# A change to a kernel

A Trainium2 kernel in raw Bass for eight cores. Each change is traced through the code before it is run; then its result is given, and at the end why.

## The inputs

From the reference program:

~~~python
kernel_name = 'mk_perceiver_d2_seqx_r8_d35dc0'
~~~

The reference program's inputs, by name, type and shape, before any split over the cores:

~~~text
x: float32 [4, 128, 128]
ctx_1024: float32 [4, 2048, 128]
mask_BxS2_bf1: bool [4, 2048]
L0_xattn_ln_x_g: float32 [128]
L0_xattn_ln_x_b: float32 [128]
L0_xattn_ln_l_g: float32 [128]
L0_xattn_ln_l_b: float32 [128]
L0_xattn_qn_g: float32 [64]
L0_xattn_kn_g: float32 [64]
L0_xattn_Wq: float32 [128, 1024]
L0_xattn_Wkv: float32 [128, 2048]
L0_xattn_Wout: float32 [1024, 128]
L0_xattn_bout: float32 [128]
L0_attn_Wq: float32 [128, 1024]
L0_attn_bq: float32 [1024]
L0_attn_Wk: float32 [128, 1024]
L0_attn_bk: float32 [1024]
L0_attn_Wv: float32 [128, 1024]
L0_attn_bv: float32 [1024]
L0_attn_Wo: float32 [1024, 128]
L0_attn_bo: float32 [128]
L0_attn_W1: float32 [128, 512]
L0_attn_b1: float32 [512]
L0_attn_W2: float32 [512, 128]
L0_attn_b2: float32 [128]
L0_attn_g1: float32 [128]
L0_attn_be1: float32 [128]
L0_attn_g2: float32 [128]
L0_attn_be2: float32 [128]
L0_ffn_Wqkv: float32 [6, 128, 3072]
L0_ffn_q_scale: float32 [6, 64]
L0_ffn_k_scale: float32 [6, 64]
L0_ffn_Wo: float32 [6, 1024, 128]
L0_ffn_ln_g: float32 [6, 128]
L0_ffn_ln_b: float32 [6, 128]
L0_ffn_W1: float32 [6, 128, 682]
L0_ffn_b1: float32 [6, 682]
L0_ffn_W2: float32 [6, 341, 128]
L0_ffn_b2: float32 [6, 128]
L1_xattn_Wq_c: float32 [128, 128]
L1_xattn_bq_c: float32 [128]
L1_xattn_Wk_s: float32 [128, 128]
L1_xattn_bk_s: float32 [128]
L1_xattn_Wv_s: float32 [128, 128]
L1_xattn_bv_s: float32 [128]
L1_xattn_Wq_s: float32 [128, 128]
L1_xattn_bq_s: float32 [128]
L1_xattn_Wk_c: float32 [128, 128]
L1_xattn_bk_c: float32 [128]
L1_xattn_Wv_c: float32 [128, 128]
L1_xattn_bv_c: float32 [128]
L1_xattn_Wg: float32 [128, 256]
L1_xattn_bg: float32 [128]
L1_attn_Wq: float32 [128, 128]
L1_attn_Wk: float32 [128, 128]
L1_attn_Wv: float32 [128, 128]
L1_attn_Wc: float32 [128, 128]
L1_attn_Ltri: float32 [16, 8, 8]
L1_ffn_router_w: float32 [8, 128]
L1_ffn_router_bias: float32 [8]
L1_ffn_sw1: float32 [128, 256]
L1_ffn_sw3: float32 [128, 256]
L1_ffn_sw2: float32 [256, 128]
L1_ffn_ew1: float32 [8, 128, 128]
L1_ffn_ew2: float32 [8, 128, 128]
~~~

## The kernel

This version passes the check below. Parts that the changes do not touch are left out, as marked.

~~~python
from contextlib import ExitStack
import concourse.bass as bass
import numpy as np
from concourse import mybir
from concourse.alu_op_type import AluOpType as ALU
F32 = mybir.dt.float32
BF16 = mybir.dt.bfloat16
F16 = mybir.dt.float16
U8 = mybir.dt.uint8
U32 = mybir.dt.uint32
ACT = mybir.ActivationFunctionType
AX = mybir.AxisListType
P = 128
# ... lines 14 to 16 left out
N = B * P
D = 128
H = 16
DH = 64
INNER = H * DH
PAIRS = INNER // P
CTX = 2048
# ... lines 24 to 28 left out
        self.eng, self.sem, self.done = eng, sem, 0
    def link(self, ins):
        ins.then_inc(self.sem, 1)
        self.done += 1
        self.eng.wait_ge(self.sem, self.done)
# ... lines 34 to 46 left out
    def sb(self, name, shape, dt=F32):
        return self.ctx.enter_context(self.nc.sbuf_tensor(f"{self.name}_{name}", shape, dt))
    def ps(self, name, shape, dt=F32):
        return self.ctx.enter_context(self.nc.psum_tensor(f"{self.name}_{name}", shape, dt))
    def sem(self, name):
        return self.nc.alloc_semaphore(f"{self.name}_{name}")
class Norm:
# ... lines 54 to 58 left out
    def vector(self, eng, own, src, dst, count, part=None):
        nc = self.nc
        first, end = part or (0, self.tiles)
        for t in range(first, end):
            last = nc.vector.bn_stats(self.stat[:, t, :], src[:, t, :])
        own.link(last)
        for t in range(first, end):
            last = nc.vector.bn_aggr(self.mv[:, t, :], self.stat[:, t, :])
        own.link(last)
        nc.vector.tensor_scalar(self.var[:, first:end], self.mv[:, first:end, 1], 1e-5, None, ALU.add).then_inc(self.var_ready, 1)
        eng.wait_ge(self.rstd_ready, count)
        for t in range(first, end):
            last = nc.vector.tensor_scalar(dst[:, t, :], src[:, t, :], self.mv[:, t, 0:1], self.rstd[:, t:t + 1],
                                           ALU.subtract, ALU.mult)
        return last
    def pool(self, eng, count, part=None):
        first, end = part or (0, self.tiles)
        eng.wait_ge(self.var_ready, count)
        self.nc.gpsimd.tensor_tensor(self.rstd[:, first:end], self.var[:, first:end], self.mhalf[:, 0:end - first], ALU.pow).then_inc(self.rstd_ready, 1)
# ... lines 78 to 94 left out
class TransformerWeights:
    FF = int(D * 4 * 2 / 3)
    FT = (FF + P - 1) // P
    LOADS, CONSTANTS = 8, 3
    def __init__(self, s):
# ... lines 100 to 102 left out
        self.tables, self.band, self.shift = s.sb("lt_tables", [P, 4, DH]), s.sb("lt_band", [P, P]), s.sb("lt_shift", [P, P])
# ... lines 104 to 107 left out
    def load_constants(self, sp, io):
        sp.dma_start(self.tables[:].rearrange("p a n -> p (a n)"), io["rotary"]).then_inc(self.const_in, 16)
        sp.dma_start(self.band[:], io["band"]).then_inc(self.const_in, 16)
        sp.dma_start(self.shift[:], io["shift"]).then_inc(self.const_in, 16)
# ... lines 112 to 131 left out
        self.before = s.sb("ca_before", [P, P])
# ... lines 133 to 160 left out
class ContextSide:
    def __init__(self, s):
        self.raw = s.sb("ctx_raw", [P, CT, D])
        self.k_T, self.q_T = s.sb("ctx_k_T", [P, CTX]), s.sb("ctx_q_T", [P, 2, P])
# ... lines 165 to 172 left out
def latent_cross_attention(nc, io, g):
    KT = CT + 1
    KEYS = KT * P
    NT = KT + 1
    LAG = 3
# ... lines 178 to 183 stand in the diff
    EARLY = 2
    GROUPS = [range(a, min(a + 4, KT)) for a in range(0, KT, 4)]
    NG = len(GROUPS)
# ... lines 187 to 192 stand in the diff
        w_kv = s.sb("w_kv", [P, 2 * INNER])
        w_out = s.sb("w_out", [P, PAIRS, D])
        cols = s.sb("cols", [P, 8])
# ... lines 196 to 206 left out
        xn_T = s.sb("xn_T", [P, KEYS])
        maskb = s.sb("maskb", [P, CTX], U8)
        pen = s.sb("pen", [P, KEYS])
        ss, root, inv, rn = (s.sb(n, [P, 2, H]) for n in ("ss", "root", "inv", "rn"))
        err = s.sb("err", [P, H])
        keys = s.sb("keys", [P, KT, PAIRS, P])
        queries = s.sb("queries", [P, PAIRS, P])
        keys_b = keys[:].bitcast(BF16).rearrange("p t c (k a) -> p t c k a", a=2)
        queries_b = queries[:].bitcast(BF16).rearrange("p c (k a) -> p c k a", a=2)
# ... lines 216 to 219 left out
        p_T = s.sb("p_T", [P, RING, 2, 2, BANK], F16)
        unused = w_q[:].bitcast(BF16)[:, 0:2 * BANK].rearrange("p (e n) -> p e n", e=2)
        sq = prob[:].rearrange("p r e n -> p (r e n)")[:, 0:2 * INNER].rearrange("p (a n) -> p a n", a=2)
# ... lines 223 to 230 stand in the diff
        x_halves = s.sb("x_halves", [P, KT, 2, D + 2], F16)
        flat_xn = xn_T[:]
        att_T = flat_xn[:, 0:INNER].rearrange("p (c q) -> p c q", q=P)
        bound, over = s.sb("bound", [P, 2, D + 1]), s.sb("over", [P, D])
        bounds = keys[:, 0, :, :].rearrange("p c k -> p (c k)")[:, 0:4 * (D + 1)].rearrange("p (a d) -> p a d", a=4)
# ... lines 236 to 238 left out
        bank = s.ps("bank", [P, 8, BANK])
# ... lines 240 to 246 left out
        pen_ready = s.sem("pen_ready")
        proj_ready, sq_ready, ss_ready, root_ready, inv_ready, rn_ready, kn_ready = (s.sem(n) for n in
            ("proj_ready", "sq_ready", "ss_ready", "root_ready", "inv_ready", "rn_ready", "kn_ready"))
# ... lines 250 to 257 stand in the diff
            ("summed", "rsum_ready", "o_even", "o_odd", "o_turned", "oT_ready", "v_ready", "att_ready"))
        latn_ready, latT_turned, latT_ready = s.sem("latn_ready"), s.sem("latT_turned"), s.sem("latT_ready")
        y_ready, x_ready = s.sem("y_ready"), s.sem("x_ready")
        mask_dram = io["mask_BxS2_bf1"]
        x_res, ident = g["x_res"], g["ident"]
        block = ctx.enter_context(nc.Block())
        def rough_banks(p, c):
            first = 2 * (c % 3) if p == 0 else 4
            return first, first + 1
        def sim_banks(u):
            return 2 * (u % 2), 2 * (u % 2) + 1
        def half(e):
            return slice(e * DH, (e + 1) * DH)
        def masked_until(p, c):
            return 2 * (p * NG + c + 1)
# ... lines 273 to 277 left out
        def _(sp):
            for c in range(4):
                tiles = slice(4 * c, 4 * c + 4)
                sp.dma_start(ctx_raw[:, tiles, :], context(slice(0, 1))[:, tiles, :]).then_inc(ctx_in[c], 16)
            sp.dma_start(w_q[:], io["L0_xattn_Wq"]).then_inc(w_q_in, 16)
            sp.dma_start(w_kv[:, 0:INNER], io["L0_xattn_Wkv"][:, 0:INNER]).then_inc(w_k_in, 16)
            for j, n in enumerate(("qn_g", "kn_g")):
                gain_in = io["L0_xattn_" + n]
                for half in range(2):
                    sp.dma_start(cols[half * DH:(half + 1) * DH, 5 + j:6 + j], gain_in.rearrange("(p a) -> p a", a=1)).then_inc(gains_in, 16)
                sp.dma_start(gain_rows[:, j, :], row(gain_in)).then_inc(gains_in, 16)
            sp.dma_start(maskb[:], mask(slice(0, 1))).then_inc(mask_in, 16)
            sp.dma_start(w_kv[:, INNER:], io["L0_xattn_Wkv"][:, INNER:]).then_inc(w_in, 16)
# ... lines 291 to 297 stand in the diff
        AFFINE_LOADS = 8
        @block.gpsimd
        def _(pool):
# ... lines 301 to 305 left out
                nc.gpsimd.tensor_tensor(xn[:, t, :], xn[:, t, :], own_rows[:, 1, :], ALU.add).then_inc(xn_ready, 1)
            nc.gpsimd.memset(pen[:, CTX:KEYS], 0.0)
            latent = slice(CT, CT + 1)
# ... lines 309 to 317 stand in the diff
                        k = (t - 1) % 2
                        pool.wait_ge(inv_ready, t)
                        own.link(nc.gpsimd.tensor_tensor(err[:], inv[:, k, :], inv[:, k, :], ALU.mult))
# ... lines 321 to 326 stand in the diff
                    if 2 <= t < CT + 2:
                        affine_tokens(t - 2)
                nc.gpsimd.tensor_tensor(xn[:, CT, :], lat[:, 0, :], over[:], ALU.mult).then_inc(xn_ready, 1)
# ... lines 330 to 333 left out
                for u in range(UNITS):
                    n = len(GROUPS[u % NG]) * P
# ... lines 336 to 339 left out
        def _(pe):
            def project(b, t):
                if t >= LAG:
                    pe.wait_ge(kn_ready, b * NT + (t - LAG + 1))
# ... lines 344 to 350 left out
                keys = xn_T[:, tile * P:(tile + 1) * P]
                for c in range(2):
                    w = w_q[:, c * BANK:(c + 1) * BANK] if t == 0 else w_kv[:, c * BANK:(c + 1) * BANK]
                    mm = nc.tensor.matmul(bank[:, 2 * (t % LAG) + c, :], keys, w, start=True, stop=True)
                mm.then_inc(proj_ready, 1)
            def turn(b, t):
                pe.wait_ge(kn_ready, b * NT + (t + 1))
                if t == 0:
                    pe.wait_ge(xnT_ready, 5)
                for half in range(2):
                    if t >= 1:
                        pe.wait_ge(kept, 2 * t - 1 + half)
                    for c in range(PAIRS // 2):
                        k = half * (PAIRS // 2) + c
                        mm = nc.tensor.transpose(bank[:, 6 + half, c * P:(c + 1) * P], kn[:, t % 2, k * P:(k + 1) * P], ident[:])
                    mm.then_inc(kn_turned, 1)
            def rough_score(p, c):
                tiles, n = slice(GROUPS[c][0], GROUPS[c][-1] + 1), len(GROUPS[c]) * P
                if p == 0:
                    pe.wait_ge(kept, 2 * (GROUPS[c][-1] + 2))
                    if c < 3:
                        pe.wait_ge(kn_ready, NT - LAG + 1 + c)
                    else:
                        pe.wait_ge(masked, masked_until(0, c - 3))
# ... lines 375 to 381 stand in the diff
                    mm = nc.tensor.matmul(bank[:, rough_banks(p, c)[e], 0:n].rearrange("p (t k) -> p t k", k=P), queries_b[half(e), p, :, 1],
                                          keys_b[half(e), tiles, p, :, 1], start=True, stop=True)
                mm.then_inc(rough_ready, 1)
            def turn_shift(p):
                pe.wait_ge(shift_ready, p + 1)
                nc.tensor.transpose(bank[:, 4, 0:P], shift[:], ident[:]).then_inc(shift_turned, 1)
# ... lines 388 to 407 stand in the diff
                if c >= 2:
                    pe.wait_ge(xnT_ready, c)
                for j in range(4):
                    mm = nc.tensor.transpose(bank[:, 6 + c % 2, j * P:(j + 1) * P], z[:, 4 * c + j, :], ident[:])
                mm.then_inc(zT_ready, 1)
            def gather(u):
                p, c = u // NG, u % NG
# ... lines 415 to 428 left out
            def turn_gathered(p):
                pe.wait_ge(o_even, p + 1)
                pe.wait_ge(o_odd, p + 1)
                if p + 2 < PAIRS:
                    pe.wait_ge(masked, masked_until(p + 2, NG - 1))
# ... lines 434 to 436 left out
            def value(p):
                pe.wait_ge(oT_ready, p + 1)
                for e in range(2):
                    h = 2 * p + e
                    mm = nc.tensor.matmul(bank[half(e), 5, 2 * P:3 * P], w_kv[:, INNER + h * DH:INNER + (h + 1) * DH], o_T[:, e, :],
                                          start=True, stop=True)
                mm.then_inc(v_ready, 1)
            def put_out(pairs):
                pe.wait_ge(att_ready, pairs[-1] + 1)
                for c in pairs:
                    mm = nc.tensor.matmul(bank[:, 3, 0:P], att_T[:, c, :], w_out[:, c, :], start=(c == 0), stop=(c == PAIRS - 1))
                if pairs[-1] == PAIRS - 1:
# ... lines 449 to 455 stand in the diff
                mm = nc.tensor.transpose(bank[:, 5, t * P:(t + 1) * P], lat_n[:, t, :], ident[:])
            mm.then_inc(latT_turned, 1)
            def batch(b):
                for t in range(EARLY, NT + LAG):
                    if t < NT:
# ... lines 461 to 471 stand in the diff
                    p, c = u // NG, u % NG
                    maxima = MAXIMA_AT.get(c, ()) if p + 1 < PAIRS else ()
                    score(p, c)
                    if maxima:
                        rough_score(p + 1, maxima[0])
# ... lines 477 to 484 left out
                    if len(maxima) > 1:
                        rough_score(p + 1, maxima[1])
# ... lines 487 to 492 left out
            for c in range(4):
                turn_context(c)
                stay_warm(WARM[c + 1])
# ... lines 496 to 499 left out
        def _(act):
# ... lines 501 to 506 left out
            def square(b, t):
                act.wait_ge(proj_ready, b * NT + (t + 1))
                if t >= 2:
                    act.wait_ge(ss_ready, b * NT + (t - 1))
                src = bank[:, 2 * (t % LAG):2 * (t % LAG) + 2, :].rearrange("p a n -> p (a n)")
                nc.scalar.activation(sq[:, t % 2, :], src, ACT.Square, scale=DH ** -0.5).then_inc(sq_ready, 1)
            def square_root(b, t):
                act.wait_ge(ss_ready, b * NT + (t + 1))
                nc.scalar.activation(root[:, t % 2, :], ss[:, t % 2, :], ACT.Sqrt).then_inc(root_ready, 1)
            def keep_turned(b, t):
                for h in range(2):
                    act.wait_ge(kn_turned, 2 * t + 1 + h)
                    four = slice(4 * h, 4 * h + 4)
                    if t == 0:
                        act.wait_ge(gain_ready, 1)
                        nc.scalar.activation(queries[:, four, :].rearrange("p c k -> p (c k)"), bank[:, 6 + h, :], ACT.Copy,
                                             scale=cols[:, 4:5]).then_inc(kept, 1)
                    else:
# ... lines 525 to 531 stand in the diff
                act.wait_ge(sim_ready, u + 1)
                if u >= RING:
                    act.wait_ge(low_even, u - RING + 1)
                    act.wait_ge(low_odd, u - RING + 1)
                nc.scalar.activation(prob[:, u % RING, :, 0:n], bank[:, first:first + 2, 0:n], ACT.Exp, bias=exp_bias, scale=unit).then_inc(exp_ready, 1)
            def keep_prob(u):
                n = len(GROUPS[u % NG]) * P
# ... lines 539 to 541 left out
                nc.scalar.copy(p_T[:, u % RING, 0, :, 0:n], prob[:, u % RING, :, 0:n]).then_inc(p_high, 1)
# ... lines 543 to 554 left out
            nc.scalar.copy(xn_T[:, CTX:KEYS], lat_T[:, 0, :]).then_inc(xnT_ready, 1)
# ... lines 556 to 559 left out
            def batch(b):
                for t in range(NT + LAG):
                    if t < NT:
                        square(b, t)
                    if 1 <= t <= NT:
                        square_root(b, t - 1)
                    if t == NT:
                        preload(ACT.Exp)
                    if t >= LAG:
                        keep_turned(b, t - LAG)
# ... lines 570 to 579 stand in the diff
                    exponent(u)
                    keep_prob(u)
                    if c == BEHIND - 1 and p > 0:
# ... lines 583 to 593 left out
        def _(dve):
            own = Chain(dve, dve_own)
            def statistics(src, tiles, at=0):
                for t in tiles:
                    last = nc.vector.bn_stats(stat[:, at + t, :], src[:, t, :])
                own.link(last)
                for t in tiles:
                    last = nc.vector.bn_aggr(mv[:, at + t, :], stat[:, at + t, :])
                own.link(last)
                every = slice(at + tiles[0], at + tiles[-1] + 1)
                nc.vector.tensor_scalar(ve[:, every], mv[:, every, 1], 1e-5, None, ALU.add).then_inc(var_ready, 1)
            def standardise(src, dst, tiles, rstd_count, signal=None, at=0):
                dve.wait_ge(rstd_ready, rstd_count)
                for t in tiles:
                    last = nc.vector.tensor_scalar(dst[:, t, :], src[:, t, :], mv[:, at + t, 0:1], rstd[:, at + t:at + t + 1],
                                                   ALU.subtract, ALU.mult)
                    if signal:
                        last.then_inc(signal, 1)
                return last
# ... lines 613 to 620 stand in the diff
            def normalise(b, t):
                dve.wait_ge(rn_ready, b * NT + (t + 1))
                if t >= 2:
                    dve.wait_ge(kn_turned, 2 * (t - 1))
                src = bank[:, 2 * (t % LAG):2 * (t % LAG) + 2, :].rearrange("p a (h e) -> p (a h) e", e=DH)
                nc.vector.tensor_tensor(kn[:, t % 2, :].rearrange("p (h e) -> p h e", e=DH), src,
                                        rn[:, t % 2, :].unsqueeze(2).to_broadcast([P, H, DH]), ALU.mult).then_inc(kn_ready, 1)
            def weigh_gains():
                dve.wait_ge(gains_in, 16 * GAIN_LOADS)
                own.link(nc.vector.tensor_tensor(gain_rows[:, 0, :], gain_rows[:, 0, :], gain_rows[:, 1, :], ALU.mult))
                nc.vector.tensor_reduce(gain[:, 2:3], gain_rows[:, 0, :], AX.X, ALU.max)
                own.link(nc.vector.tensor_reduce(gain[:, 3:4], gain_rows[:, 0, :], AX.X, ALU.min, negate=True))
# ... lines 633 to 640 left out
            def mask_part(p, c):
                lo, n = c * BANK, len(GROUPS[c]) * P
                dve.wait_ge(rough_ready, p * NG + c + 1)
                for e in range(2):
                    if p + c > 0:
                        dve.wait_ge(masked, masked_until(p, c) - 3 + e)
                    nc.vector.tensor_tensor_reduce(out=unused[:, e, 0:n], in0=bank[:, rough_banks(p, c)[e], 0:n], in1=pen[:, lo:lo + n], scale=1.0,
                                                   scalar=-3e38, op0=ALU.add, op1=ALU.max, accum_out=mx[:, e, c:c + 1]).then_inc(masked, 1)
            def row_max(p):
                dve.wait_ge(masked, masked_until(p, NG - 1))
                if p == 0:
# ... lines 652 to 658 stand in the diff
                nc.vector.tensor_tensor(p_T[:, u % RING, 1, 0, 0:n], prob[:, u % RING, 0, 0:n], p_T[:, u % RING, 0, 0, 0:n],
                                        ALU.subtract).then_inc(low_even, 1)
            def normalise_gathered(p):
                dve.wait_ge(summed, NG * (p + 1))
# ... lines 663 to 670 left out
            def affine():
                dve.wait_ge(affine_in, 16 * AFFINE_LOADS)
                own.link(nc.vector.tensor_tensor(lat[:], lat_n[:], rows[:, 2:3, :].to_broadcast([P, B, D]), ALU.mult))
                nc.vector.tensor_tensor(lat[:], lat[:], rows[:, 3:4, :].to_broadcast([P, B, D]), ALU.add)
            def bound_tokens():
# ... lines 676 to 681 left out
                nc.vector.tensor_tensor(own_rows[:], rows[:, 0:2, :], over[:].unsqueeze(1).to_broadcast([P, 2, D]), ALU.mult).then_inc(over_ready, 1)
# ... lines 683 to 687 left out
            def attention(b):
                for t in range(NT + LAG):
                    if 2 <= t <= NT + 1:
                        normalise(b, t - 2)
                    if 1 <= t <= NT:
                        invert(b, t - 1)
                    if t == 2:
                        dve.wait_ge(mask_in, 16)
                        nc.vector.tensor_scalar(pen[:, 0:CTX].rearrange("a (t p) -> a t p", p=P), maskb[:].rearrange("a (p t) -> a t p", p=P),
# ... lines 697 to 704 stand in the diff
                    p, c = u // NG, u % NG
                    if c == 0 and p > 1:
                        attend(p - 2)
                    if p + 1 < PAIRS:
                        for k in MAXIMA_AT.get(c, ()):
                            mask_part(p + 1, k)
# ... lines 711 to 723 left out
            statistics(x_res, range(B), at=CT)
            measure(0)
            own.link(standardise(x_res, lat, range(B), 1, at=CT))
            statistics(lat, range(B), at=CT)
            measure(1)
            standardise(lat, lat_n, range(B), 3, at=CT).then_inc(latn_ready, 1)
# ... lines 730 to 740 left out
def linear_attention(nc, io, g):
# ... lines 742 to 744 left out
    PH = PAIRS // HALVES
    GROUPS = [range(0, 3), range(3, 6), range(6, PAIRS)]
    K_BANK, V_BANK, Q_BANK, SUM_BANK, MEET_BANK, TURN_BANK = 0, 2, 4, 0, 3, 6
    WARM = (8, 4, 4)
    WO_BANK, XT_BANK, F_BANK, Y_BANK, WARM_BANK = 0, 1, 2, 6, 7
    with ExitStack() as ctx:
# ... lines 751 to 765 left out
        bank = s.ps("bank", [P, 8, BANK])
# ... lines 767 to 775 left out
        x_res, ident = g["x_res"], g["ident"]
        block = ctx.enter_context(nc.Block())
        def part(i):
            return slice(i * BANK, (i + 1) * BANK)
# ... lines 780 to 782 left out
        def kept(n, e):
# ... lines 784 to 799 left out
        def _(pe):
            def stay_warm(n):
                for _ in range(n):
                    nc.tensor.matmul(bank[:, WARM_BANK, 0:P], ident[:], ident[:], start=True, stop=True)
            stay_warm(WARM[0])
# ... lines 805 to 825 left out
            stay_warm(WARM[1])
# ... lines 827 to 846 left out
            stay_warm(WARM[2])
# ... lines 848 to 857 left out
        def _(act):
# ... lines 859 to 863 left out
            nc.scalar.copy(src_T[:], bank[:, K_BANK, 0:P]).then_inc(srcT_ready, 1)
# ... lines 865 to 868 left out
            for i in range(HALVES):
                act.wait_ge(q_proj, i + 1)
                for c in range(PH):
                    p = i * PH + c
                    last = nc.scalar.activation(q_neg[:, p, :], bank[:, Q_BANK + i, c * P:(c + 1) * P], ACT.Relu, bias=col_nq[:, p:p + 1], scale=-1.0)
                mark = own.mark(last)
                for c in range(PH):
                    p = i * PH + c
                    last = nc.scalar.activation(q_pos[:, p, :], bank[:, Q_BANK + i, c * P:(c + 1) * P], ACT.Relu, bias=w.col_q[:, p:p + 1])
                last.then_inc(qpos_ready, 1)
                own.until(mark)
                half = slice(i * PH, (i + 1) * PH)
                nc.scalar.activation(q_exp[:, half, :], q_neg[:, half, :], ACT.Exp, scale=-1.0).then_inc(qexp_ready, 1)
            act.wait_ge(ones_ready, 1)
            for n in range(len(GROUPS)):
                act.wait_ge(kv_made, n + 1)
                nc.scalar.copy(kept(n, 1), sums(n, 1)).then_inc(kv_second, 1)
            nc.scalar.activation(warm[:], ident[:, 0:1], ACT.Gelu)
            act.wait_ge(o_turned, 1)
            nc.scalar.copy(o_T[:, 0:PH, :].rearrange("p c q -> p (c q)"), bank[:, TURN_BANK, :]).then_inc(oT_first, 1)
            act.wait_ge(x1_turned, 1)
            nc.scalar.copy(x1_T[:], bank[:, XT_BANK, 0:P]).then_inc(x1T_ready, 1)
# ... lines 891 to 894 left out
        def _(dve):
# ... lines 896 to 914 left out
            for i in range(HALVES):
                dve.wait_ge(qpos_ready, i + 1)
                dve.wait_ge(qexp_ready, i + 1)
                half = slice(i * PH, (i + 1) * PH)
                nc.vector.tensor_tensor(q_phi[:, half, :], q_pos[:, half, :], q_exp[:, half, :], ALU.add).then_inc(qphi_ready, 1)
            dve.wait_ge(ones_ready, 1)
            for n in range(len(GROUPS)):
                dve.wait_ge(kv_made, n + 1)
                nc.vector.tensor_copy(kept(n, 0), sums(n, 0)).then_inc(kv_first, 1)
            for n, pairs in enumerate(GROUPS):
# ... lines 925 to 930 left out
                nc.vector.tensor_tensor(o_tok[:, pairs[0] * P:(pairs[0] + m) * P].rearrange("p (h n) -> p h n", n=DH), num[:, :, 0:DH],
                                        den[:, heads].unsqueeze(2).to_broadcast([P, 2 * m, DH]), ALU.mult).then_inc(o_ready, 1)
# ... lines 933 to 946 left out
def local_transformer(nc, io, g):
# ... lines 948 to 950 left out
    FF = int(D * 4 * 2 / 3)
# ... lines 952 to 955 left out
    GROUPS = 2
    PG = PAIRS // GROUPS
    UNITS = 2 * GROUPS
    WG = PG * P
    STEPS = 2 * GROUPS
    KEYS, QUERIES = (0, 2), (1, 3)
# ... lines 962 to 965 left out
    OUT_BANK, OUT_TURN_BANK = ((0, 1), (2, 3)), (5, 6)
# ... lines 967 to 969 left out
    with ExitStack() as ctx:
# ... lines 971 to 973 left out
        tables, band, shift = w.tables, w.band, w.shift
# ... lines 975 to 986 left out
        mx = s.sb("mx", [P, UNITS, PG])
# ... lines 988 to 992 left out
        bank = s.ps("bank", [P, 8, BANK])
        small = [bank[:, SMALL_BANK[grp], 0:8 * HG].rearrange("p (a s h) -> p a s h", a=4, h=HG) for grp in range(GROUPS)]
        (dve_own, pool_own, zeros_ready, bf_ready, rot_ready, xc_ready, xT_made, xsT_ready, proj_ready, sq_ready, raw_ready,
         ss_ready, root_ready, rn_ready, key_ready, query_ready, v_made, v_ready) = (s.sem(n) for n in (
# ... lines 997 to 1005 left out
        x_res, ident = g["x_res"], g["ident"]
# ... lines 1007 to 1019 left out
        def _(pool):
# ... lines 1021 to 1031 left out
            for layer in range(LAYERS):
# ... lines 1033 to 1035 left out
                def make_keys(grp):
# ... lines 1037 to 1047 left out
                    nc.gpsimd.tensor_tensor(x, x, rn[:, m, :].unsqueeze(2).to_broadcast(heads), ALU.mult).then_inc(key_ready, 1)
# ... lines 1049 to 1054 left out
        def _(pe):
# ... lines 1056 to 1062 left out
            for layer in range(LAYERS):
# ... lines 1064 to 1067 left out
                def project(m):
                    first = (m % 2 == 0) * INNER + m // 2 * WG
                    nc.tensor.matmul(bank[:, m, :], xs_T[:], w_qkv[:, u, first:first + WG], start=True, stop=True).then_inc(proj_ready, 1)
                def stay_warm(n, at):
                    for i in range(n):
                        nc.tensor.matmul(bank[:, at, :], ident_b[:], band_b[:].unsqueeze(1).to_broadcast([P, PG, P]), start=True, stop=True)
# ... lines 1074 to 1091 left out
                def score(grp):
# ... lines 1093 to 1098 left out
                    for i in range(PG):
                        for e in range(2):
                            half = slice(e * DH, (e + 1) * DH)
# ... lines 1102 to 1187 left out
                for c in range(FT):
                    for lin, to in enumerate((GATE_BANK, LIN_BANK)):
                        first = (1 - lin) * FF + c * P
# ... lines 1191 to 1206 left out
        def _(act):
# ... lines 1208 to 1210 left out
            for layer in range(LAYERS):
# ... lines 1212 to 1218 left out
                def keep_raw(grp):
                    nc.scalar.copy(raw[:, grp, :], bank[:, KEYS[grp], :]).then_inc(raw_ready, 1)
                def square_root(grp):
                    wait(ss_ready, GROUPS, grp + 1)
                    nc.scalar.activation(root[:, 2 * grp:2 * grp + 2, :], small[grp][:, 0], ACT.Sqrt).then_inc(root_ready, 1)
                def keep_keys(grp):
                    wait(key_turned, GROUPS, grp + 1)
                    nc.scalar.copy(k_T[:, pairs(grp), :].rearrange("p c n -> p (c n)"), bank[:, STEP_TURN_BANK[0], :]).then_inc(kT_ready, 1)
                def keep_queries(grp):
                    wait(query_turned, GROUPS, grp + 1)
                    nc.scalar.copy(q_T[:, pairs(grp), :].rearrange("p c n -> p (c n)"), bank[:, STEP_TURN_BANK[1], :]).then_inc(qT_ready, 1)
# ... lines 1230 to 1232 left out
                def keep_prob(j):
                    wait(prob_turned, UNITS, j + 1)
                    nc.scalar.copy(p_T[:, j].rearrange("p c n -> p (c n)"), bank[:, PROB_BANK[j], :]).then_inc(pT_ready, 1)
                def keep_out(grp):
                    wait(out_turned, GROUPS, grp + 1)
                    nc.scalar.copy(o_T[:, pairs(grp), 1:1 + P], bank[:, OUT_TURN_BANK[grp], :].rearrange("p (c n) -> p c n", n=P)).then_inc(oT_ready, 1)
                def keep_values(grp):
                    wait(v_made, GROUPS, grp + 1)
                    nc.scalar.copy(v[:, grp * HG:(grp + 1) * HG, 0:DH], bank[:, V_BANK[grp], :].rearrange("p (h e) -> p h e", e=DH)).then_inc(v_ready, 1)
                wait(xT_made, 1, 1)
                nc.scalar.copy(xs_T[HALF:P, 1:P], bank[HALF:P, XT_BANK, 0:P - 1]).then_inc(xsT_ready, 1)
# ... lines 1244 to 1251 left out
                if beside:
                    act.wait_ge(side_turned, layer + 1)
                    n = len(CONTEXT_TILES[layer]) * P
                    nc.scalar.copy(ctx_T[:, 0:n], bank[:, SIDE_TURN_BANK, 0:n]).then_inc(sideT_ready, 1)
# ... lines 1256 to 1288 left out
        def _(dve):
# ... lines 1290 to 1295 left out
            for layer in range(LAYERS):
# ... lines 1297 to 1303 left out
                def bound_squares(grp, summed):
                    own.until(summed)
                    ss = small[grp][:, 0]
                    nc.vector.tensor_scalar(ss, ss, 1e-24, None, ALU.max).then_inc(ss_ready, 1)
                def rope_and_root(grp):
                    m, two = QUERIES[grp], slice(2 * grp, 2 * grp + 2)
                    heads = [P, HG, DH]
                    ss, norm_of, err, rn_q = (small[grp][:, k] for k in range(4))
# ... lines 1312 to 1336 left out
                    nc.vector.tensor_tensor(x, x, rn_q[:, 1, :].unsqueeze(2).to_broadcast(heads), ALU.mult).then_inc(query_ready, 1)
                def maximum(j):
                    wait(sim_ready, GROUPS, j // 2 + 1)
                    nc.vector.tensor_reduce(mx[:, j, :], bank[:, SCORE_BANK[j], :].rearrange("p (c n) -> p c n", n=P), AX.X, ALU.max).then_inc(max_ready, 1)
                    wait(max_ready, UNITS, j + 1)
                    nc.vector.tensor_tensor(prob[:, j, :].rearrange("p (c n) -> p c n", n=P), bank[:, SCORE_BANK[j], :].rearrange("p (c n) -> p c n", n=P),
                                            mx[:, j, :].unsqueeze(2).to_broadcast([P, PG, P]), ALU.subtract).then_inc(less_ready, 1)
# ... lines 1344 to 1346 left out
                def keep_out(j):
                    grp, e = j // 2, j % 2
                    half = bank[:, OUT_BANK[grp][e], 0:PG * (DH + 1)].rearrange("p (i d) -> p i d", d=DH + 1)
                    wait(pv_ready, UNITS, j + 1)
                    nc.vector.reciprocal(rsum[:, grp, e], half[:, :, DH]).then_inc(rsum_ready, 1)
                    wait(rsum_ready, UNITS, j + 1)
                    nc.vector.tensor_tensor(out[:, grp, :].rearrange("p (i e d) -> p e i d", e=2, d=DH)[:, e], half[:, :, 0:DH],
                                            rsum[:, grp, e].unsqueeze(2).to_broadcast([P, PG, DH]), ALU.mult).then_inc(out_ready, 1)
# ... lines 1355 to 1386 left out
def two_way_attention(nc, io, g):
# ... lines 1388 to 1390 left out
    with ExitStack() as ctx:
# ... lines 1392 to 1400 left out
        top, bias, psumr, rsum = (s.sb(n, [P, B]) for n in ("top", "bias", "psumr", "rsum"))
# ... lines 1402 to 1404 left out
        c_T, both, both_T = s.sb("c_T", [P, B, P]), s.sb("both", [P, B, 2, D]), s.sb("both_T", [P, B, 2, P])
        u, diff = s.sb("u", [P, B, D]), s.sb("diff", [P, B, D])
        bank = s.ps("bank", [P, 8, BANK])
# ... lines 1408 to 1416 left out
        x_res, ident = g["x_res"], g["ident"]
# ... lines 1418 to 1422 left out
        def _(pe):
            def stay_warm(n):
                for _ in range(n):
                    nc.tensor.matmul(bank[:, WARM_BANK, 0:P], ident[:], ident[:], start=True, stop=True)
# ... lines 1427 to 1495 left out
        def _(act):
# ... lines 1497 to 1500 left out
            def keep_prob(c):
                act.wait_ge(p_turned, c + 1)
                nc.scalar.copy(p_T[:, 4 * c:4 * c + 4, :].rearrange("p t q -> p (t q)"), bank[:, c % 2, :]).then_inc(pT_ready, 1)
            def keep_context(b):
                act.wait_ge(c_ready, b + 1)
                nc.scalar.copy(c_T[:, b, :], bank[:, 2, 0:P]).then_inc(cT_ready, 1)
            act.wait_ge(char_turned, 1)
            nc.scalar.copy(char_T[:].rearrange("p b n -> p (b n)"), bank[:, 4, 0:N]).then_inc(charT_ready, 1)
# ... lines 1509 to 1523 left out
            nc.scalar.copy(p2_T[:].rearrange("p b e q -> p (b e q)"), bank[:, 6:8, :].rearrange("p a n -> p (a n)")[:, 0:2 * N]).then_inc(p2T_ready, 1)
            for e in range(2):
                act.wait_ge(both_turned, e + 1)
                nc.scalar.copy(both_T[:, :, e, :], bank[:, 4 + e, 0:N].rearrange("p (b n) -> p b n", b=B)).then_inc(bothT_ready, 1)
# ... lines 1528 to 1530 left out
        def _(dve):
# ... lines 1532 to 1540 left out
            for c in range(CK):
                dve.wait_ge(sc_ready, c + 1)
                last = nc.vector.tensor_reduce(tops[:, c:c + 1], bank[:, 4 + c, :], AX.X, ALU.max)
            own.link(last)
            own.link(nc.vector.tensor_reduce(top[:], tops[:], AX.X, ALU.max))
            nc.vector.tensor_scalar(bias[:], top[:], -SCALE, None, ALU.mult).then_inc(max_ready, 1)
# ... lines 1547 to 1550 left out
            nc.vector.tensor_tensor(prob2[:].rearrange("p b e n -> p (b e) n"), small,
                                    top2[:].rearrange("p b e -> p (b e)").unsqueeze(2).to_broadcast(per_row), ALU.subtract).then_inc(sub2_ready, 1)
# ... lines 1553 to 1564 left out
            nc.vector.tensor_tensor(both[:, :, 0, :], both[:, :, 0, :], rows[:, 0:1, :].to_broadcast([P, B, D]), ALU.add).then_inc(both_ready, 1)
# ... lines 1566 to 1580 left out
def causal_linear_attention(nc, io, g):
# ... lines 1582 to 1584 left out
    XT_BANK, Q_BANK, K_BANK, V_BANK, SUM_BANK, L_BANK, OUT_BANK, WARM_BANK = 0, 1, 2, 3, 4, 6, 7, 7
    WARM = (3, 4)
    with ExitStack() as ctx:
# ... lines 1588 to 1590 left out
        l_raw, l_mask, before = late.l_raw, late.l_mask, late.before
# ... lines 1592 to 1596 left out
        bank = s.ps("bank", [P, 8, BANK])
# ... lines 1598 to 1601 left out
        x_res, ident = g["x_res"], g["ident"]
# ... lines 1603 to 1610 left out
        def _(pe):
            def stay_warm(n):
                for _ in range(n):
                    nc.tensor.matmul(bank[:, WARM_BANK, 0:P], ident[:], ident[:], start=True, stop=True)
# ... lines 1615 to 1653 left out
        def _(dve):
# ... lines 1655 to 1663 left out
            for i in range(HALVES):
# ... lines 1665 to 1667 left out
                last = nc.vector.tensor_reduce(of_half(y[:], i), met[:, i], AX.X, ALU.add)
# ... lines 1669 to 1671 left out
def mixture_of_experts(nc, io, g):
# ... lines 1673 to 1678 left out
    with ExitStack() as ctx:
# ... lines 1680 to 1688 left out
        den, big, half = (s.sb(n, [P, B, 1]) for n in ("den", "big", "half"))
# ... lines 1690 to 1692 left out
        bank = s.ps("bank", [P, 8, BANK])
# ... lines 1694 to 1697 left out
        x_res, ident = g["x_res"], g["ident"]
# ... lines 1699 to 1703 left out
        def _(pe):
            def stay_warm(n):
                for _ in range(n):
                    nc.tensor.matmul(bank[:, WARM_BANK, 0:P], ident[:], ident[:], start=True, stop=True)
# ... lines 1708 to 1752 left out
        def _(dve):
# ... lines 1754 to 1757 left out
            for b in range(B):
                last = nc.vector.max(out=best[:, b, :], in_=sel[:, b, :])
            own.link(last)
            for b in range(B):
                last = nc.vector.max_index(out=idx[:, b, :], in_max=best[:, b, :], in_values=sel[:, b, :])
            indexed = own.mark(last)
            dve.wait_ge(silu_ready, 1)
            first = own.mark(nc.vector.tensor_tensor(silu[:, 0, :], bank[:, 2, 0:N], silu[:, 0, :], ALU.mult))
# ... lines 1766 to 1836 left out
def shape_constants():
    f = np.float32
    half = np.arange(0, DH, 2, dtype=f)
# ... lines 1840 to 1885 left out
        own = {f"in_{n}_dram": np.ascontiguousarray(arrays[f"in_{n}_dram"][b:b + 1]) for n in SPLIT}
# ... lines 1887 to 1892 left out
~~~

## The check

Each version is built for the chip and then run in the instruction-level simulator with its race detector on. The run must end, and the outputs must be finite and agree with the reference within bounds. A version can fail by a data race, a semaphore race, a deadlock, NaN or inf, wrong values, a read of memory that it has not written, or a refusal by the build. The simulator fills memory that was never written with NaN and refuses most reads of bytes that still belong to an earlier tile.

## Change 1, to the kernel above

~~~diff
--- before.py
+++ after.py
@@ -178,6 +178,7 @@
     RING = 3
     BEHIND = 2
     WARM = (24, 1, 2, 2, 0)
+    WARM_TOP = 14
     NORM_MAX = 12.0
     TOP_PROB = 2.0 ** 15
     MARGIN = 1.25
@@ -187,6 +188,8 @@
     UNITS = PAIRS * NG
     MAXIMA_AT = {0: (0, 1), 1: (2,), 2: (3, 4)}
     OUT_AT, TOP_AT = NG - 2, NG - 1
+    TABLE_AT = 8
+    TERMS = 1 + 4
     with ExitStack() as ctx:
         s = Stage(nc, ctx, "xa")
         w_q = s.sb("w_q", [P, INNER])
@@ -223,8 +226,9 @@
         kn = p_T[:].rearrange("p r a e n -> p (r a e n)").bitcast(F32)[:, 0:2 * INNER].rearrange("p (a n) -> p a n", a=2)
         mx = s.sb("mx", [P, 2, NG])
         shift = s.sb("shift", [P, P])
-        shift_T = s.sb("shift_T", [P, 2, P], BF16)
-        mask_T = s.sb("mask_T", [P, KEYS], BF16)
+        shift_T = s.sb("shift_T", [P, 2, 4, P], BF16)
+        mask_rows = s.sb("mask_rows", [P, NG, P])
+        mask_T = s.sb("mask_T", [P, NG, P], BF16)
         rsum = s.sb("rsum", [P, 2])
         o = s.sb("o", [P, 2, D])
         o_T = s.sb("o_T", [P, 2, P])
@@ -250,8 +254,9 @@
         kn_turned, kept = s.sem("kn_turned"), s.sem("kept")
         gain_ready = s.sem("gain_ready")
         over_ready, x_high, x_halved = s.sem("over_ready"), s.sem("x_high"), s.sem("x_halved")
-        rough_ready, masked, shift_set, shift_ready, shift_turned, shiftT_ready, mask_row = (s.sem(n) for n in
-            ("rough_ready", "masked", "shift_set", "shift_ready", "shift_turned", "shiftT_ready", "mask_row"))
+        rough_ready, masked, shift_set, shift_ready, shift_turned, shiftT_ready, mask_in_rows, mask_set = (s.sem(n) for n in
+            ("rough_ready", "masked", "shift_set", "shift_ready", "shift_turned", "shiftT_ready", "mask_in_rows", "mask_set"))
+        sums_ready = s.sem("sums_ready")
         sim_ready, exp_ready, p_high, low_even, low_odd = (s.sem(n) for n in
             ("sim_ready", "exp_ready", "p_high", "low_even", "low_odd"))
         summed, rsum_ready, o_even, o_odd, o_turned, oT_ready, v_ready, att_ready = (s.sem(n) for n in
@@ -291,7 +296,13 @@
             sp.dma_start(w_out[:], io["L0_xattn_Wout"].rearrange("(c p) n -> p c n", p=P)).then_inc(w_in, 16)
             sp.dma_start(rows[:, 4, :], row(io["L0_xattn_bout"])).then_inc(w_in, 16)
             side.load(sp, io)
-            sp.wait_ge(kept, 2)
+            sp.wait_ge(pen_ready, 1)
+            sp.wait_ge(shift_set, 3)
+            for e in range(2):
+                first = e * DH + 1
+                for j in range(4):
+                    sp.dma_start(mask_rows[first + j:first + j + 1, 0:4, :], pen[0:1, 0:CTX].rearrange("a (c j p) -> a j c p", c=4, j=4)[:, j]).then_inc(mask_in_rows, 16)
+                sp.dma_start(mask_rows[first:first + 1, 4, :], pen[0:1, CTX:KEYS]).then_inc(mask_in_rows, 16)
             g["linear"].load(sp, io)
         W_LOADS = 3
         GAIN_LOADS = 6
@@ -309,9 +320,13 @@
             for n, tiles in enumerate((latent, slice(0, 4), latent, slice(4, 8), slice(8, 12), slice(12, 16))):
                 pool.wait_ge(var_ready, n + 1)
                 power(rstd[:, tiles], ve[:, tiles], g["mhalf"][:, 0:tiles.stop - tiles.start]).then_inc(rstd_ready, 1)
-            own.link(nc.gpsimd.memset(shift[:], 0.0))
-            nc.gpsimd.memset(shift[:].rearrange("q (e a) -> q e a", e=2)[:, :, 0:1], 1.0).then_inc(shift_set, 1)
-            nc.gpsimd.memset(mask_T[:], 1.0).then_inc(shift_set, 1)
+            nc.gpsimd.memset(shift[:], 0.0).then_inc(shift_set, 1)
+            for e in range(2):
+                tile_of = ident[half(e), e * DH + 1:e * DH + 5].unsqueeze(2).to_broadcast([DH, 4, P])
+                for k in range(2):
+                    last = nc.gpsimd.tensor_copy(shift_T[half(e), k, :, :], tile_of)
+            last.then_inc(shift_set, 1)
+            nc.gpsimd.memset(mask_rows[:], 1.0).then_inc(shift_set, 1)
             for b in range(B):
                 for t in range(NT + 1):
                     if t >= 1:
@@ -321,6 +336,12 @@
                         own.link(nc.gpsimd.tensor_tensor(err[:], err[:], ss[:, k, :], ALU.mult))
                         own.link(nc.gpsimd.tensor_scalar(err[:], err[:], -0.5, 1.5, ALU.mult, ALU.add))
                         nc.gpsimd.tensor_tensor(rn[:, k, :], inv[:, k, :], err[:], ALU.mult).then_inc(rn_ready, 1)
+                    if t < NT:
+                        pool.wait_ge(sums_ready, t + 1)
+                        nc.gpsimd.tensor_scalar(ss[:, t % 2, :], ss[:, t % 2, :], 1e-16, None, ALU.max).then_inc(ss_ready, 1)
+                    if t == TABLE_AT:
+                        pool.wait_ge(mask_in_rows, 16 * 10)
+                        nc.gpsimd.tensor_copy(mask_T[:], mask_rows[:]).then_inc(mask_set, 1)
                     if t == 2:
                         pool.wait_ge(zT_ready, 4)
                         pool.wait_ge(over_ready, 1)
@@ -375,7 +396,7 @@
                 elif c > 0:
                     pe.wait_ge(masked, masked_until(p, c - 1))
                 else:
-                    pe.wait_ge(shiftT_ready, p)
+                    pe.wait_ge(shiftT_ready, 2 * p)
                     if p >= 3:
                         pe.wait_ge(att_ready, p - 2)
                 for e in range(2):
@@ -388,20 +409,21 @@
             def score(p, c):
                 u = p * NG + c
                 if c == 0:
-                    pe.wait_ge(shiftT_ready, p + 1)
+                    pe.wait_ge(shiftT_ready, 2 * (p + 1))
                     if p == 0:
-                        pe.wait_ge(mask_row, 2)
+                        pe.wait_ge(mask_set, 1)
                         pe.wait_ge(masked, masked_until(0, NG - 1))
                 if u >= 2:
                     pe.wait_ge(exp_ready, u - 1)
+                n = len(GROUPS[c])
+                for e in range(2):
+                    terms = slice(e * DH, e * DH + TERMS)
+                    nc.tensor.matmul(bank[:, sim_banks(u)[e], 0:n * P].rearrange("k (j q) -> k j q", q=P), mask_T[terms, c, :],
+                                     shift_T[terms, p % 2, 0:n, :], start=True, stop=False)
                 for j, t in enumerate(GROUPS[c]):
                     for e in range(2):
-                        nc.tensor.matmul(bank[:, sim_banks(u)[e], j * P:(j + 1) * P], keys[half(e), t, p, :], queries[half(e), p, :],
-                                         start=True, stop=False)
-                    for e in range(2):
-                        rows_of = slice(e * DH, e * DH + 2)
-                        mm = nc.tensor.matmul(bank[:, sim_banks(u)[e], j * P:(j + 1) * P], mask_T[rows_of, t * P:(t + 1) * P],
-                                              shift_T[rows_of, p % 2, :], start=False, stop=True)
+                        mm = nc.tensor.matmul(bank[:, sim_banks(u)[e], j * P:(j + 1) * P], keys[half(e), t, p, :], queries[half(e), p, :],
+                                              start=False, stop=(j == n - 1))
                 mm.then_inc(sim_ready, 1)
             def turn_context(c):
                 pe.wait_ge(z_ready, 4 * c + 4)
@@ -449,7 +471,7 @@
                     mm.then_inc(y_ready, 1)
             def stay_warm(n):
                 for _ in range(n):
-                    nc.tensor.matmul(bank[:, 4, 0:P], ident[:], ident[:], start=True, stop=True)
+                    nc.tensor.matmul(bank[:, 7, 0:P], ident[:], ident[:], start=True, stop=True)
             stay_warm(WARM[0])
             pe.wait_ge(latn_ready, 1)
             for t in range(B):
@@ -461,11 +483,11 @@
                         project(b, t)
                     if t >= LAG:
                         turn(b, t - LAG)
-                    if t == NT + 1:
-                        rough_score(0, 0)
-                        rough_score(0, 1)
+                    if t >= NT and t - NT < 2:
+                        rough_score(0, t - NT)
                 for c in range(2, NG):
                     rough_score(0, c)
+                stay_warm(WARM_TOP)
                 turn_shift(0)
                 pe.wait_ge(w_in, 16 * W_LOADS)
                 for u in range(UNITS):
@@ -525,7 +547,11 @@
                         nc.scalar.copy(keys[:, t - 1, four, :].rearrange("p c k -> p (c k)"), bank[:, 6 + h, :]).then_inc(kept, 1)
             def keep_shift(p):
                 act.wait_ge(shift_turned, p + 1)
-                nc.scalar.copy(shift_T[:, p % 2, :], bank[:, 4, 0:P]).then_inc(shiftT_ready, 1)
+                if p == 0:
+                    act.wait_ge(shift_set, 2)
+                for e in range(2):
+                    top = slice(e * DH, e * DH + 1)
+                    nc.scalar.copy(shift_T[top, p % 2, :, :], bank[top, 4, 0:P].unsqueeze(1).to_broadcast([1, 4, P])).then_inc(shiftT_ready, 1)
             def exponent(u):
                 n = len(GROUPS[u % NG]) * P
                 first = sim_banks(u)[0]
@@ -570,10 +596,6 @@
                 act.wait_ge(xn_ready, CT + 1)
                 act.wait_ge(proj_ready, NT)
                 nc.scalar.copy(x_halves[:, :, 0, 0:D], xn[:]).then_inc(x_high, 1)
-                act.wait_ge(shift_set, 2)
-                act.wait_ge(pen_ready, 1)
-                for e in range(2):
-                    nc.scalar.copy(mask_T[e * DH:e * DH + 1, :], pen[e * DH:e * DH + 1, :]).then_inc(mask_row, 1)
                 keep_shift(0)
                 for u in range(UNITS):
                     p, c = u // NG, u % NG
@@ -613,8 +635,7 @@
             def reduce(b, t):
                 dve.wait_ge(sq_ready, t + 1)
                 head = sq[:, t % 2, :].rearrange("p (h e) -> p h e", e=DH)
-                own.link(nc.vector.tensor_reduce(ss[:, t % 2, :], head, AX.X, ALU.add))
-                nc.vector.tensor_scalar(ss[:, t % 2, :], ss[:, t % 2, :], 1e-16, None, ALU.max).then_inc(ss_ready, 1)
+                nc.vector.tensor_reduce(ss[:, t % 2, :], head, AX.X, ALU.add).then_inc(sums_ready, 1)
             def invert(b, t):
                 dve.wait_ge(root_ready, b * NT + (t + 1))
                 nc.vector.reciprocal(inv[:, t % 2, :], root[:, t % 2, :]).then_inc(inv_ready, 1)
@@ -652,7 +673,7 @@
                     dve.wait_ge(shift_set, 1)
                 else:
                     dve.wait_ge(shift_turned, p)
-                nc.vector.tensor_reduce(shift[:].rearrange("q (e a) -> q e a", e=2)[:, :, 1], mx[:], AX.X, ALU.max, negate=True).then_inc(shift_ready, 1)
+                nc.vector.tensor_reduce(shift[:].rearrange("q (e a) -> q e a", e=2)[:, :, 0], mx[:], AX.X, ALU.max, negate=True).then_inc(shift_ready, 1)
             def keep_low(u):
                 n = len(GROUPS[u % NG]) * P
                 dve.wait_ge(p_high, u + 1)
@@ -697,8 +718,10 @@
                                                 1.0, BIG, ALU.subtract, ALU.mult).then_inc(pen_ready, 1)
                     if t < NT:
                         reduce(b, t)
-                dve.wait_ge(pen_ready, b + 1)
-                for c in range(NG):
+                    elif t - NT < 2:
+                        dve.wait_ge(pen_ready, 1)
+                        mask_part(0, t - NT)
+                for c in range(2, NG):
                     mask_part(0, c)
                 row_max(0)
                 for u in range(UNITS):
~~~

### Trace

**Step 1. The hunks, in the diff's order.**
- Constants: `WARM_TOP = 14`, `TABLE_AT = 8`, `TERMS = 5`.
- Buffers: `shift_T` grows to [P,2,4,P], `mask_rows` [P,NG,P] is new, `mask_T` becomes [P,NG,P].
- Semaphores: `mask_row` becomes `mask_in_rows` and `mask_set`; `sums_ready` is new.
- SP: drops the wait on `kept` 2, waits on `pen_ready` 1 and `shift_set` 3, and issues ten small DMAs from `pen` into `mask_rows`.
- Pool: memset of `shift`, four copies of identity columns into `shift_T`, memset of `mask_rows`; it takes over the `max` on `ss`, and casts `mask_rows` to `mask_T` at t = 8.
- PE: `shiftT_ready` counts double; `score` runs the mask matmul first, over the whole bank; `stay_warm` moves from bank 4 to bank 7; 14 warm matmuls are added before `turn_shift(0)`; the first two `rough_score` calls are split over two trips.
- ACT: `keep_shift` copies one row per head; the mask copies are gone.
- DVE: `reduce` loses its `max`; `mask_part(0, 0)` and `(0, 1)` move into the loop; `row_max` writes column 0.

**Step 2. Counts and shapes of the mask table.** KT = 17, NG = 5, NT = 18. The DMAs number 2 × (4 + 1) = 10, and the pool waits on `16 * 10`. For e = 1, `first` = 65, and rows 65 to 68 receive tiles 4c + j as [1,4,128] on both sides. `TERMS` = 5 covers rows 64 to 68. Row 64 stays 1.0 from the memset, so its product with row 64 of `shift_T` adds the shift. `ident[half(e), e*DH+1:e*DH+5]` is one exactly where the partition is 65 + j, so row 65 + j selects block j. In group 4, rows 66 to 68 of the table hold 1.0, but block 0 has zeros there. The arithmetic agrees with the old two-row form.

**Step 3. Are the table's bytes ordered?** `memset(mask_rows[:], 1.0).then_inc(shift_set, 1)` is the third increment, and SP waits for 3. The cast follows `pool.wait_ge(mask_in_rows, 16 * 10)`, and the PE waits on `mask_set` 1. The DMA also reads `pen[0:1, CTX:KEYS]`, set by an earlier pool memset on the same partition. One Q7 core works its own share in order, and that memset precedes the increments. The DVE part of `pen` is covered by `pen_ready`. The table is written before it is read.

**Step 4. Shift rows.** `row_max` writes `[:, :, 0]`, columns 0 and 64; the transpose puts them on rows 0 and 64, which `keep_shift` reads. For p = 0 ACT waits on `shift_set` 2, after the identity copies, so the row write lands last. Two increments per pair match `2 * (p + 1)` and `2 * p`. A ScalarE read of PSUM and write to SBUF, starting at partitions 0 and 64, is legal.

**Step 5. Accumulation in `score`.** The Trainium skill's PSUM page says that `first_mm` clears the whole 2 KiB bank's bits. Each bank gets one mask matmul with `start=True` over 0:n*P, then key matmuls with `start=False` on the same columns. Heads use different banks. No bit of another open group is cleared, and each column is summed once with the mask.

**Step 6. The move of `max` to the pool.** Could it deadlock? Pool trip t waits on `inv_ready` t, which needs `ss_ready` t from trip t−1, then on `sums_ready` t+1. DVE trip t runs `normalise(t-2)`, needing `rn_ready` t−1 from pool trip t−1, then `invert(t-1)`, then `reduce(t)`. At t = 0, 9 and 17 each wait has its source earlier in the chain. `ss[:, t % 2]` is overwritten by `reduce(t)` only after `rn_ready` t−1, which follows the pool's linked read of tile t−2. No cycle appears.

**Step 7. Early rough scores.** At t = 18 PE needs `kept` 10 and `kn_ready` 16, both earlier; at t = 19 it needs `kn_ready` 17, which DVE gives at its trip 18 before `mask_part(0, 0)`. DVE trip 19 needs `kn_turned` 32, set by `turn(15)` in PE trip 18. Banks 0 and 1 last held projection 15, whose normalisation is `kn_ready` 16. These calls progress and their banks are free.

**Step 8. `WARM_TOP` on bank 7.** Is bank 7 idle before `turn_shift(0)`? `rough_score(0, 4)` waits on `kept` 2 × (16 + 2) = 36, every copy of banks 6 and 7. The 14 added matmuls do not disturb those reads.

**Step 9. The older calls of `stay_warm`.** The definition moved for them too. `WARM` = (24, 1, 2, 2, 0), and the loop is `for c in range(4): turn_context(c); stay_warm(WARM[c + 1])`. `turn_context` writes `bank[:, 6 + c % 2, j * P:(j + 1) * P]`.
- c = 0: transposes into bank 6, then one warm matmul into bank 7. No conflict with the bank 6 reader.
- c = 1: four transposes fill bank 7, columns 0 to 511, and `mm.then_inc(zT_ready, 1)` brings the count to 2. Next on the PE queue are two matmuls into `bank[:, 7, 0:P]`, with no wait between.
- c = 2: `pe.wait_ge(xnT_ready, 2)`, transposes into bank 6, then two more matmuls into bank 7. Only at c = 3 is `xnT_ready` 3 awaited.
- c = 3: bank 7 again, but `WARM[4]` is 0.

**Step 10. Does a line close c = 1?** The transposed context has to leave bank 7 for `xn_T` through another engine. The copying lines, 556 to 559, are left out, but the `xnT_ready` waits at c = 2 and 3 exist for that evacuation. A reader released by `zT_ready` 2 is unordered with the warm matmuls, issued after that increment. The PE performs no wait in `stay_warm`. Previously they landed in bank 4, which `turn_context` does not use.

The PE write and the evacuating read thus meet in one bank with nothing ordering them. The PSUM page says such an overlap raises `PSUM_COLLISION`, and that matmuls complete in issue order, so tile 4's transpose may also be replaced by an identity product before it is copied.

**Step 11. Weighing.** The table, shift rows, accumulation and semaphore counts hold together, and no new operand looks illegal. The fault is the bank change in `stay_warm`: at c = 1 the two warm matmuls overwrite columns 0 to 127 of bank 7 while the context transposes await copying. The missing order is there on every schedule. Wrong keys for tile 4 would follow, but the race detector should speak first. The forecast is a data race on PSUM bank 7, early in the kernel.

Verdict before the run: it fails with a data race (chance of passing: 4 in 100).

### Result

The version failed with a data race.

~~~text
PsumBankConflict: PSUM bank conflict (core 0): Activation READ(xa_bank) and the earlier PE WRITE(xa_bank) both use PSUM bank 7, partitions 0-31, and nothing orders them: the earlier instruction is PE instruction #36 and engine Activation is only synchronized with PE instructions through #34.
Prior Instruction I-499 :  PE Matmult out=[dt.float32@xa_bank_set+3584:[[4096, 128], [1, 128]]] in=[dt.float32@g_ident_set:[[128, 128], [1, 128]], dt.float32@g_ident_set:[[128, 128], [1, 128]]] start_tensor_calc=True stop_tensor_calc=True tile_size=(128, 128) tile_position=(0, 0) 
Current Instruction I-2361 : ACT Activation wait:S[xa_zT_ready]>=2 out=[dt.float32@xa_xn_T_set+512:[[2176, 128], [1, 512]]] in=[dt.float32@xa_bank_set+3584:[[4096, 128], [1, 512]], dt.float32@xa_cols_set+1:[[8, 128], [1, 1]], dt.float32@xa_cols_set:[[8, 128], [1, 1]], 0] func=ActivationFunctionType.Identity  update:S[xa_xnT_ready]++1
~~~

## Trying a fix

Steps 9 and 10 found it: PE #36, `I-499`, is a c = 1 warm matmul in bank 7, and Activation `I-2361`, released by `xa_zT_ready` 2, is ordered only through PE #34. The repair must return the early warm calls to bank 4 and keep `WARM_TOP` on 7.

~~~diff
--- before.py
+++ after.py
@@ -470,7 +470,7 @@
                 if pairs[-1] == PAIRS - 1:
                     mm.then_inc(y_ready, 1)
-            def stay_warm(n):
+            def stay_warm(n, at=4):
                 for _ in range(n):
-                    nc.tensor.matmul(bank[:, 7, 0:P], ident[:], ident[:], start=True, stop=True)
+                    nc.tensor.matmul(bank[:, at, 0:P], ident[:], ident[:], start=True, stop=True)
             stay_warm(WARM[0])
             pe.wait_ge(latn_ready, 1)
@@ -488,5 +488,5 @@
                 for c in range(2, NG):
                     rough_score(0, c)
-                stay_warm(WARM_TOP)
+                stay_warm(WARM_TOP, 7)
                 turn_shift(0)
                 pe.wait_ge(w_in, 16 * W_LOADS)
~~~

The context warm calls go back to bank 4, as in the passing kernel. The `WARM_TOP` calls cannot use bank 4, which `mask_part(0, 2)` may still read; bank 7 is free, since `rough_score(0, 4)` awaited `kept` 36. No count or allocation changes. The remaining risk is a second fault in the mask table, the shift rows or the moved `max`, which the early stop could have hidden; recounting their waits shows none. Chance of passing: 85 in 100.

The patched version failed with a data race.

~~~text
RaceCondition: Serialization hazard (Pool instruction with Q7 core 4 reading SBUF partitions 64-79 then Pool instruction with Q7 core 0 reading SBUF partitions 64-79): the earlier instruction is Pool instruction #13 and engine Pool is only synchronized with Pool instructions through #11 when the current instruction issues; two Q7 cores both reading, or both writing, the same 16 SBUF partitions at the same time can corrupt data and hang the Pool engine (seen on trn2 hardware). Make the Pool engine wait for the earlier instruction's completion before it issues the current one.
Earlier instruction:
I-135 :  PL TensorTensor wait:S[xa_var_ready]>=6 out=[dt.float32@xa_rstd_set+12:[[17, 128], [1, 4]]] in=[dt.float32@xa_ve_set+12:[[17, 128], [1, 4]], dt.float32@g_mhalf_set:[[64, 128], [1, 4]]] op=AluOpType.pow  update:S[xa_rstd_ready]++1
Current instruction:
[cut]
~~~

### A second try, on top of the first

The bank 7 conflict is gone, and a fault it hid now shows. The report cuts off the current instruction. Pool #13, `I-135`, is the last `power`, reading full width, so core 4 serves partitions 64-79. Pool is ordered only through #11. The full memset of `shift` and the copies for e = 0 follow; the copies for e = 1 read `ident[half(1), ...]` from partition 64, where Pool counts core 0 from the operand's start. The change added these copies and removed the memset's `own.link`. Their writes meet the same hazard against the memsets of `shift` and `mask_rows`. Every operand must start at partition 0. Adding identity columns 1:5 and 65:69 over all partitions gives the same table, since only one term is nonzero anywhere, and needs no added waits.

~~~diff
--- before.py
+++ after.py
@@ -322,8 +322,7 @@
                 power(rstd[:, tiles], ve[:, tiles], g["mhalf"][:, 0:tiles.stop - tiles.start]).then_inc(rstd_ready, 1)
             nc.gpsimd.memset(shift[:], 0.0).then_inc(shift_set, 1)
-            for e in range(2):
-                tile_of = ident[half(e), e * DH + 1:e * DH + 5].unsqueeze(2).to_broadcast([DH, 4, P])
-                for k in range(2):
-                    last = nc.gpsimd.tensor_copy(shift_T[half(e), k, :, :], tile_of)
+            tile_of = [ident[:, e * DH + 1:e * DH + 5].unsqueeze(2).to_broadcast([P, 4, P]) for e in range(2)]
+            for k in range(2):
+                last = nc.gpsimd.tensor_tensor(shift_T[:, k, :, :], tile_of[0], tile_of[1], ALU.add)
             last.then_inc(shift_set, 1)
             nc.gpsimd.memset(mask_rows[:], 1.0).then_inc(shift_set, 1)
~~~

Both adds start at partition 0, so each Q7 core keeps its own sixteen partitions from the powers through the memset of `mask_rows`, and no pair of cores meets. The table still holds exact zeros and ones, and `shift_set` still reaches 3. The new risks are a build refusal of the broadcast fp32 inputs with a bf16 output, and another fault still hidden later in the mask table or shift rows. Both look smaller than the fault removed. Chance of passing: 80 in 100.

The patched version passed the check.

The run confirms that both reported faults are gone and that the adds build; the second patch was run only on top of the first, and nothing was run on a chip. The patches cure both without an added wait, and give up of the change only the move of the early warm calls to bank 7. "Every operand must start at partition 0" is too strong: the message itself offers a wait for the earlier instruction. The first forecast's "shows none" was refuted by the second run.

## Why change 1 failed

Two rules decide the two faults. The Trainium skill's PSUM page asks for an order between engines in one bank and quadrant. Before the change the early warm matmuls wrote bank 4, which `turn_context` never touches, so they needed no wait.

The second rule is the detector's: two Pool instructions in which different Q7 cores both read, or both write, the same 16 SBUF partitions need a completion wait or an explicit drain between them. Cores are counted from the operand's start partition, and program order does not hold them together. Before the change this stretch had only full-width operands. The old `own.link` after the first memset ordered the two writes of `shift`; it would not have separated the new copies from the memset of `mask_rows` behind them.

On a chip. The PSUM overlap can raise `PSUM_COLLISION`, and otherwise an identity product can replace tile 4's transpose before ACT reads it. The Pool overlap can corrupt data or hang the engine, as the message says. Neither was run here.

The trace in hindsight. Steps 9 and 10 decided the first result. Step 10 inferred the evacuating copy because its lines are left out; the first message shows that read. Step 8's reading, that bank 7 is free by `WARM_TOP`, is borne out by the patched version, which keeps that call on bank 7.

The trace named no second fault, and step 11's claim that the table and the shift rows hold together was false for the copies that fill `shift_T`. Step 2 checked the values of the identity columns and step 11 found no illegal operand, but neither asked which Q7 cores serve an operand that starts at partition 64. The first run stopped before that could show. The patched version keeps the mask DMAs, `score` and the pool's `max` as they are, which bears steps 3, 5 and 6 out; of the table work only the filling of `shift_T` had to change.

To carry over. When a shared helper such as a warm-up matmul is pointed at another PSUM bank for one new call, check every older call of it: which engine still has to read that bank at that point, and which PE wait stands between. For each new Pool instruction, check also the start partition of its operands. Where that puts a different core on sixteen partitions that another Pool instruction also reads, or also writes, the two need a completion wait or an explicit drain between them, or operands that start at the same partition. Operands on disjoint partitions, such as the two halves here, do not meet each other.
